# Hybrid layers: masked attention, selective state-space scan, dense and routed expert feed-forwards

A Trainium2 kernel in raw Bass, and a series of changes to it. Each change is traced through the code, then its result is given.

The kernel keeps the token array `X` in SBUF and passes it through attention, a routed expert feed-forward, a selective state-space layer, a dense feed-forward and a second routed feed-forward. Each engine has its own instruction stream, and named semaphores carry every dependency between streams, with `Chain` counting steps inside one engine. In the scan, work goes in groups of 512 tokens and N states: the scalar and vector engines scale the transposed `du` by `B_T`, the tensor engine transposes the product into `decay_ps`, and the vector engine scans it. The tensor engine then sums the states in `bank[0]` and `bank[1]`, while `bank[2]` and `bank[3]` carry the `du` transposes and `bank[3]` also the output of `y_of`. Loops of the scan are unrolled, and waits such as `c_scaled_last`, `c_uT` and `c_gated` decide when a bank may be written again.

## The inputs

The reference program's inputs, by name, type and shape:

~~~text
L0_attn_a_input_data: float32 [16, 256, 128]
L0_attn_a_qk: float32 [128, 128]
L0_attn_a_ov: float32 [128, 128]
L0_attn_b_ln1_g: float32 [128]
L0_attn_b_ln1_b: float32 [128]
L0_attn_b_w_in: float32 [128, 512]
L0_attn_b_w_conv: float32 [256, 4]
L0_attn_b_b_conv: float32 [256]
L0_attn_b_w_xproj: float32 [256, 96]
L0_attn_b_w_dt: float32 [64, 256]
L0_attn_b_b_dt: float32 [256]
L0_attn_b_A_log: float32 [256, 16]
L0_attn_b_Dp: float32 [256]
L0_attn_b_w_out: float32 [256, 128]
L0_attn_b_ln2_g: float32 [128]
L0_attn_b_ln2_b: float32 [128]
L0_attn_b_w_ff1: float32 [128, 512]
L0_attn_b_b_ff1: float32 [512]
L0_attn_b_w_ff2: float32 [512, 128]
L0_attn_b_b_ff2: float32 [128]
L0_ffn_Wg: float32 [128, 8]
L0_ffn_W1: float32 [8, 128, 256]
L0_ffn_W2: float32 [8, 256, 128]
~~~

## The kernel

This version passes the check below. Parts that the changes do not touch are left out, as marked.

~~~python
from contextlib import ExitStack
import concourse.bass as bass
from concourse import mybir
P = 128
ALU = mybir.AluOpType
ACT = mybir.ActivationFunctionType
AX = mybir.AxisListType.X
F32 = mybir.dt.float32
BF16 = mybir.dt.bfloat16
I32 = mybir.dt.int32
EPS = 1e-5
MASKED = -1e30
DIGITS = 15
class Chain:
    def __init__(self, eng, sem):
        self.eng, self.sem = eng, sem
        self.base, self.i, self.per, self.trips, self.k = 0, None, 0, 0, 0
    def loop(self, i, per, trips):
        self.base += self.k
        self.i, self.per, self.trips, self.k = i, per, trips, 0
    def end(self):
        assert self.k == self.per, (self.k, self.per)
        self.base += self.per * self.trips
        self.i, self.k = None, 0
    def step(self, ins):
        ins.then_inc(self.sem, 1)
        self.k += 1
    def wait(self):
        at = self.base + self.k
        self.eng.wait_ge(self.sem, at if self.i is None else self.i * self.per + at)
    def link(self, ins):
        self.step(ins)
        self.wait()
def hybrid_kernel(nc, x_in, qk, ov, ln1_g, ln1_b, w_in, w_conv, b_conv, w_xproj, w_dt, b_dt, A_log, Dp, w_out,
                  ln2_g, ln2_b, w_ff1, b_ff1, w_ff2, b_ff2, Wg, W1, W2, out, normed_rows, routed_out):
    B, S, D = x_in.shape
    T = B * S
    NT = T // P
    E = Wg.shape[1]
    F = W1.shape[2]
    FC = F // P
    CAP = max(1, T // E)
    RT = (T + E * (P - 1)) // P
    DI, TAPS = w_conv.shape
    NB = DI // P
    N = A_log.shape[1]
    R = w_dt.shape[0]
    FF = w_ff1.shape[1]
    FFC = FF // P
    G = 512
    NG = T // G
    GT = G // P
    GB = G // S
    PAD = TAPS - 1
    SP_ = S + PAD
    PR = R + 2 * N
    R8 = 8
    LOW = 6
    assert NT * E == 256 and RT % 6 == 3 and FF == 2 * DI and TAPS == GT and S == 2 * P
    with ExitStack() as ctx:
        def sb(name, shape, dt=F32):
            return ctx.enter_context(nc.sbuf_tensor(name, shape, dt))
        def sem(name):
            return ctx.enter_context(nc.semaphore(name))
        bank = [ctx.enter_context(nc.psum_tensor(f"bank{k}", [P, 512], F32)) for k in range(4)]
        decay_ps = ctx.enter_context(nc.psum_tensor("decay_ps", [P, 2, NB, G], F32))
        bank += [decay_ps[:, s, b, :] for s in range(2) for b in range(NB)]
        bank = [b[:, :] for b in bank]
        X = sb("X", [P, NT, D])
# ... lines 70 to 77 left out
        XN = r_zs[:, 0, :].rearrange("p (j d) -> p j d", j=NT)
# ... lines 79 to 83 left out
        Y = r_zs[:, 1, :].rearrange("p (j d) -> p j d", j=NT)
        XA = r_delta[:, 0, :].rearrange("p (j d) -> p j d", j=NT)
# ... lines 86 to 91 left out
        def carve(at, *shape):
            n = 1
            for k in shape:
                n *= k
            names = " ".join("abcd"[:len(shape)])
            v = work[:, at:at + n]
            if len(shape) > 1:
                v = v.rearrange(f"p ({names}) -> p {names}", **dict(zip("abcd", shape)))
            return v
        xn_a = carve(0, 2, 2, P)
        xT_a = carve(512, 2, S)
        uv_a = carve(1024, 2, 512)
        sc_a = carve(2048, 2, 384)
        pr_a = carve(2816, 2, 384)
        pT_a = carve(3584, 2, 384)
        xs = carve(0, 2, GT, P)
        xsT = carve(1024, 2, G)
        pe = carve(2048, E, NT)
        prob = carve(2304, E, NT)
        fA = carve(2560, E, NT)
        fB = carve(2816, E * NT // 2).bitcast(BF16).rearrange("p (e j) -> p e j", e=E)
        above = carve(2944, E * NT // 2).bitcast(BF16).rearrange("p (e j) -> p e j", e=E)
        fC = carve(3072, E, NT)
        incl = carve(3328, E, NT)
# ... lines 116 to 174 left out
        factor = sb("factor", [P, 2, NT])
        offset = sb("offset", [P, 2, NT])
        rs, nmr, rs2, nmr2 = factor[:, 0], offset[:, 0], factor[:, 1], offset[:, 1]
        nmax = sb("nmax", [P, 2, 2])
        psum_e = sb("psum_e", [P, 2, 2])
        rinv = sb("rinv", [P, 2, 2])
        Wg_s = sb("Wg_s", [P, E])
        g1, b1 = sb("g1", [P, 1]), sb("b1", [P, 1])
        g2, b2 = sb("g2", [P, 1]), sb("b2", [P, 1])
        win_s = sb("win_s", [P, 2 * DI])
        wfold = sb("wfold", [P, TAPS, DI])
        dBuT1 = sb("dBuT1", [P, GT, DI])
        dBuT = [wfold, dBuT1]
        duT = sb("duT", [P, 2, GT - 1, DI])
        C_bc2 = sb("C_bc2", [P, 2, G])
        C_bc = [C_bc2[:, 0], C_bc2[:, 1], win_s[:, :]]
        B_T = sb("B_T", [P, NT, N])
# ... lines 192 to 205 left out
        wff2_s = wff[:, 1].rearrange("p (c d) -> p c d", c=FFC)
        yT = wff[:, :, :].rearrange("p a (k d) -> p (a k) d", d=DI)
        bff1_s = sb("bff1_s", [P, FFC])
        bff2_s = sb("bff2_s", [P, D])
        ones_row = sb("ones_row", [1, P])
        s_first_const = sem("s_first_const")
        s_const = sem("s_const")
        s_ff = sem("s_ff")
        s_tables = sem("s_tables")
        s_passed = sem("s_passed")
        s_x = [sem(f"s_x{q}") for q in range(4)]
        s_attn_w = sem("s_attn_w")
        s_weights = sem("s_weights")
        s_experts = [sem(f"s_experts{n}") for n in range(2)]
        v_chain, a_chain, g_chain = sem("v_chain"), sem("a_chain"), sem("g_chain")
        a_xn = sem("a_xn")
# ... lines 222 to 234 left out
        class Turn:
            def __init__(self, tag):
                self.xs = sem(f"{tag}_xs")
                self.ps = sem(f"{tag}_ps")
                self.xT = sem(f"{tag}_xT")
        class Ffn:
            def __init__(self, l):
                self.ahead = (0, 1)[l]
                self.turn = Turn(f"f{l}")
                self.logits = sem(f"f{l}_logits")
                self.shifted = sem(f"f{l}_shifted")
                self.exps = sem(f"f{l}_exps")
                self.to_turn = sem(f"f{l}_to_turn")
                self.turned = sem(f"f{l}_turned")
                self.flags = sem(f"f{l}_flags")
                self.counts = sem(f"f{l}_counts")
                self.routed = sem(f"f{l}_routed")
                self.kept = sem(f"f{l}_kept")
                self.hot_tile = sem(f"f{l}_hot_tile")
                self.tile_ids = sem(f"f{l}_tile_ids")
                self.hot_place = sem(f"f{l}_hot_place")
                self.source_ps = sem(f"f{l}_source_ps")
                self.source = sem(f"f{l}_source")
                self.loaded = [sem(f"f{l}_loaded{u}") for u in range(2)]
                self.x_ps = sem(f"f{l}_x_ps")
                self.x = sem(f"f{l}_x")
                self.h_ps = sem(f"f{l}_h_ps")
                self.h = sem(f"f{l}_h")
                self.y_ps = sem(f"f{l}_y_ps")
                self.y = sem(f"f{l}_y")
                self.stored = sem(f"f{l}_stored")
                self.gathered = [sem(f"f{l}_gathered{g}") for g in range(NG)]
                self.added = sem(f"f{l}_added")
# ... lines 268 to 275 left out
        m_z_ps = sem("m_z_ps")
        m_z = sem("m_z")
        m_dt_ps = sem("m_dt_ps")
        m_dt = sem("m_dt")
        m_bt_ps = sem("m_bt_ps")
        m_bt = sem("m_bt")
        s_c_rows = [sem(f"s_c_rows{s}") for s in range(2)]
        m_raw_ps = sem("m_raw_ps")
        m_raw = sem("m_raw")
        m_soft = sem("m_soft")
        m_delta = sem("m_delta")
        m_du = sem("m_du")
        c_zero = sem("c_zero")
        c_uT_ps = sem("c_uT_ps")
        c_uT = sem("c_uT")
        c_scaled = sem("c_scaled")
        c_scaled_last = sem("c_scaled_last")
        c_dBu = sem("c_dBu")
        c_decay = sem("c_decay")
# ... lines 295 to 314 left out
        def col(v, axis=1):
            return v.unsqueeze(axis)
        def over_tiles(v):
            return col(v, 2).broadcast_to([P, E, NT])
        def over_experts(v):
            return col(v, 1).broadcast_to([P, E, NT])
        def by_tile(v):
            return v.rearrange("p e j -> p j e")
        c_rows = routed_out[0:N * T // D, :].rearrange("(n a) d -> n (a d)", n=N)
        STEPS = NG * N
        def tokens_of(g):
            return slice(g * G, (g + 1) * G)
        def rows(routed, i):
            return routed[bass.ds(i * (3 * P), 3 * P), :].rearrange("(k p) d -> p k d", p=P)
        def apart(eng, semaphore, value):
            eng.wait_ge(semaphore, value)
            eng.sem_inc(s_passed, 1)
        block = ctx.enter_context(nc.Block())
        N_WEIGHTS = 18
        X1_BANK = (3, 1)
        SUM_LAG = 3
        DU_TURNS = (9, 11, 13, 15)
        Y_LAG = 2
        Y_TURNS = (4, 6)
        GATES = (4, 6)
        FIRST = 1
        ATT_LOOP = (B - 4) // 2
        @block.sync
        def _(sp):
            for q in range(4):
                a, b = q * NT // 4, (q + 1) * NT // 4
                sp.dma_start(X[:, a:b, :], x_tiles[:, a:b, :]).then_inc(s_x[q], 16)
            sp.dma_start(qk_s[:, :], qk).then_inc(s_attn_w, 16)
            sp.dma_start(ov_s[:, :], ov).then_inc(s_attn_w, 16)
            def experts(n):
                sp.dma_start(W1s, W1.rearrange("e d f -> d e f")).then_inc(s_experts[n], 16)
                for c in range(FC):
                    sp.dma_start(W2s[:, :, c, :], W2[:, c * P:(c + 1) * P, :].rearrange("e p d -> p e d")).then_inc(
                        s_experts[n], 16)
            experts(0)
            def ld(dst, src):
                sp.dma_start(dst, src).then_inc(s_weights, 16)
            with nc.allow_non_contiguous_dma(reason="small weights"):
                ld(Wg_s[:, :], Wg)
                for v, w in ((g1, ln1_g), (b1, ln1_b), (g2, ln2_g), (b2, ln2_b)):
                    ld(v[:, :], w.rearrange("(p a) -> p a", a=1))
                ld(win_s[:, :], w_in)
                ld(wconv_row[0:1, :, :], w_conv.rearrange("(a c) k -> a k c", a=1))
                ld(wconv_s[:, :], w_conv[P:2 * P, :])
                ld(bconv_s[:, :], b_conv.rearrange("(b p) -> p b", p=P))
                ld(wx_s[:, :, :], w_xproj.rearrange("(b p) r -> p b r", p=P))
                ld(wdt_s[:, :], w_dt)
                ld(bdt_s[:, :], b_dt.rearrange("(b p) -> p b", p=P))
                ld(Aneg[:, :, :], A_log.rearrange("(b p) n -> p b n", p=P))
                ld(Dp_s[:, :], Dp.rearrange("(b p) -> p b", p=P))
                ld(wout_s[:, :, :], w_out.rearrange("(b p) d -> p b d", p=P))
                ld(bff1_s[:, :], b_ff1.rearrange("(c p) -> p c", p=P))
                ld(bff2_s[:, :], b_ff2.rearrange("(a d) -> a d", a=1).broadcast_to([P, D]))
            def keep_normed(f):
                sp.wait_ge(f.turn.xs, NG)
                sp.dma_start(normed_rows.rearrange("(j p) d -> p j d", p=P), XN).then_inc(f.kept, 16)
            def routed_tiles(f):
                def store(i):
                    sp.wait_ge(f.y, i + 2)
                    sp.dma_start(rows(routed_out, i), ry).then_inc(f.stored, 16)
                sp.sem_inc(f.stored, 16)
                with sp.Fori(0, RT // 3) as i:
                    store(i)
            keep_normed(ffn[0])
            routed_tiles(ffn[0])
            for g in range(NG):
                sp.wait_ge(m_dt, g + 1)
                sp.dma_start(c_rows[:, tokens_of(g)], proj[R + N:PR, g % 2]).then_inc(s_c_rows[g % 2], 16)
            for s in range(2):
                sp.wait_ge(s_c_rows[s], 16 * NG // 2)
            for m in range(STEPS):
                g, n = m // N, m % N
                if m > 2:
                    sp.wait_ge(c_hC, m - 2)
                sp.dma_start(C_bc[m % 3], c_rows[n:n + 1, tokens_of(g)].broadcast_to([P, G])).then_inc(s_C[m % 3], 16)
            sp.wait_ge(c_yd, 2 * NG)
            sp.dma_start(wff1_s, w_ff1).then_inc(s_ff, 16)
            sp.dma_start(wff2_s, w_ff2.rearrange("(c p) d -> p c d", p=P)).then_inc(s_ff, 16)
            experts(1)
            keep_normed(ffn[1])
            routed_tiles(ffn[1])
            for g in range(NG):
                a, b = g * GT, (g + 1) * GT
                sp.wait_ge(ffn[1].added, g + 1)
                sp.dma_start(out_tiles[:, a:b, :], X[:, a:b, :]).then_inc(s_out, 16)
            sp.wait_ge(s_out, 16 * NG)
        @block.gpsimd
        def _(pool):
            ch = Chain(pool, g_chain)
            def slot_tables():
                pool.iota(places, [[1, P], [0, R8]], base=0, channel_multiplier=0,
                          allow_small_or_imprecise_dtypes=True).then_inc(s_tables, 1)
                pool.iota(tiles_k, [[1, RT], [0, R8]], base=0, channel_multiplier=0,
                          allow_small_or_imprecise_dtypes=True).then_inc(s_tables, 1)
            ch.step(pool.memset(ident[:, :], 0.0))
            ch.link(pool.memset(mask[:, :], 0.0))
            ch.step(pool.affine_select(out=ident[:, :], in_=ident[:, :], compare_op=ALU.not_equal, fill=1.0, base=0,
                                       pattern=[[-1, P]], channel_multiplier=1))
            ch.link(pool.affine_select(out=mask[:, P:S], in_=mask[:, P:S], compare_op=ALU.is_ge, fill=MASKED, base=0,
                                       pattern=[[-1, P]], channel_multiplier=1))
            pool.sem_inc(s_first_const, 1)
            ch.step(pool.memset(not_before_b[:, :], -1.0))
            ch.step(pool.memset(resets[:, :, :], 1.0))
# ... lines 423 to 484 left out
        def _(act):
            ch = Chain(act, a_chain)
            A = nc.scalar.activation
            act.preload_act_table(ACT.Exp)
            def attend(n, c=0):
                s = (n + c) % 2 if isinstance(n, int) else c % 2
                def has(k):
                    return not isinstance(n, int) or 0 <= n + c + k < B
                if has(-1):
                    act.wait_ge(a_pT_ps, n + c)
                    A(pT_a[:, 1 - s], bank[7 - s][:, 0:384], ACT.Copy).then_inc(a_pT, 1)
                if has(0):
                    act.wait_ge(a_max, (n * 2) + (2 * c + 2))
                    A(pr_a[:, s, 0:P], sc_a[:, s, 0:P], ACT.Exp, scale=-1.0, bias=nmax[:, s, 0:1],
                      accum_out=psum_e[:, s, 0:1])
                    A(pr_a[:, s, P:P + S], sc_a[:, s, P:P + S], ACT.Exp, scale=-1.0, bias=nmax[:, s, 1:2],
                      accum_out=psum_e[:, s, 1:2]).then_inc(a_exp, 1)
                if has(1):
                    act.wait_ge(a_uv_ps, n + (c + 2))
                    A(uv_a[:, 1 - s, 0:S], bank[3 - s][:, 0:S], ACT.Copy).then_inc(a_uv, 1)
                    A(uv_a[:, 1 - s, S:2 * S], bank[3 - s][:, S:2 * S], ACT.Copy)
            for n in range(-1, FIRST):
                attend(n)
            with act.Fori(0, ATT_LOOP) as i:
                for c in range(2):
                    attend(i * 2, FIRST + c)
            for n in range(FIRST + 2 * ATT_LOOP, B + 1):
                attend(n)
            def normed_tokens(f):
                for g in range(NG):
                    if g > 1:
                        act.wait_ge(f.logits, g - 1)
                    act.wait_ge(f.turn.ps, g + 1)
                    A(xsT[:, g % 2], bank[g % 4], ACT.Copy).then_inc(f.turn.xT, 1)
            def route_ffn(f):
                act.wait_ge(f.shifted, 1)
                A(pe, pe, ACT.Exp).then_inc(f.exps, 1)
                act.wait_ge(f.hot_tile, 1)
                A(tile_ids[:, 0], hot_tile, ACT.Copy, scale=rows_p[:, 0:1]).then_inc(f.tile_ids, 1)
                act.preload_act_table(ACT.Gelu)
                def tiles(i):
                    for s in range(3):
                        act.wait_ge(f.h_ps, i * 3 + (s + 1))
                        A(rhT[:, s], bank[s][:, 0:F], ACT.Gelu).then_inc(f.h, 1)
                with act.Fori(0, RT // 3) as i:
                    tiles(i)
            normed_tokens(ffn[0])
# ... lines 532 to 536 left out
            def second_block(g):
                act.wait_ge(m_conv, g + 1)
                A(xm[:, 1, g * G:(g + 1) * G], conv_sum[:, g % 2], ACT.Silu, bias=bconv_s[:, 1:2]).then_inc(m_x1, 1)
            for g in range(NG):
# ... lines 541 to 545 left out
                act.wait_ge(m_x1_ps, g + 1)
                A(conv_sum[:, g % 2], bank[X1_BANK[g % 2]], ACT.Copy, scale=wconv_s[:, PAD:TAPS]).then_inc(m_taps, 1)
                act.wait_ge(m_z_ps, g + 1)
                for b in range(NB):
# ... lines 550 to 568 left out
                    A(ln_part[s], ln_part[s], ACT.Ln, bias=one_c[:, 0:1]).then_inc(m_soft, 1)
            ch.end()
            act.wait_ge(m_bt, NG)
            act.wait_ge(m_delta, NG + 2)
            def turned_du(g, k):
                act.wait_ge(c_uT_ps, g * GT + (k + 1))
                A(duT[:, g % 2, k], bank[3][:, 0:DI], ACT.Copy).then_inc(c_uT, 1)
            def turned_y(g):
                act.wait_ge(c_y, (g + 1) * N)
                if g > 0:
                    act.wait_ge(c_yd, NB * g)
                A(yT[:, 0:2], bank[0].rearrange("p (k d) -> p k d", k=2), ACT.Copy)
                A(yT[:, 2:4], bank[1].rearrange("p (k d) -> p k d", k=2), ACT.Copy).then_inc(c_yT, 1)
            def scaled(m):
                g, n = m // N, m % N
                if m > 1:
                    act.wait_ge(c_dBu, m - 1)
                if n == 0:
                    act.wait_ge(c_uT, (g + 1) * (GT - 1))
                for k in range(GT - 1):
                    last = A(dBuT[m % 2][:, k, :], duT[:, g % 2, k], ACT.Copy, scale=B_T[:, g * GT + k, n:n + 1])
                last.then_inc(c_scaled, 1)
# ... lines 591 to 610 left out
            with act.Fori(0, NG // 2) as i:
                for s in range(2):
                    if s == 0:
                        act.wait_ge(c_gated, NB * NG)
                    apart(act, p_xa, i * 2 + (s + 1))
                    A(ygs[:, s], xm[:, :, bass.ds(i * (2 * G) + s * G, G)], ACT.Copy).then_inc(p_yg, 1)
                    for q in range(GT):
                        j = i * (2 * GT) + (s * GT + q)
                        last = A(XA[:, bass.ds(j, 1), :], X[:, bass.ds(j, 1), :], ACT.Identity,
                                 scale=rs[:, bass.ds(j, 1)], bias=nmr[:, bass.ds(j, 1)])
                    last.then_inc(p_xl, 1)
            act.preload_act_table(ACT.Gelu_apprx_tanh)
            f = ffn[1]
            def hidden(g):
                for c in range(FFC):
                    act.wait_ge(d_h_ps, g * FFC + (c + 1))
                    A(hT[:, c], bank[2 + c], ACT.Gelu_apprx_tanh, bias=bff1_s[:, c:c + 1]).then_inc(d_h, 1)
            def normed_group(g):
                act.wait_ge(f.logits, g + 1)
                act.wait_ge(f.turn.ps, g + 2)
                A(xsT[:, 1], bank[6], ACT.Copy).then_inc(f.turn.xT, 1)
            act.sem_inc(f.logits, 1)
            hidden(0)
            with act.Fori(0, NG - 1) as g:
                hidden(g + 1)
                normed_group(g)
            normed_group(NG - 1)
            route_ffn(ffn[1])
        @block.vector
        def _(dve):
            V = nc.vector
            ch = Chain(dve, v_chain)
            FACTOR_STEPS = 18
            def norm_factors(at=slice(0, NT), n=NT, twice=False):
                st, k = stats[:, at, :], 2 if twice else 1
                mean, var = mean2[:, at], var4[:, at]
                v, t, r, o = (x[:, 0:k, at] for x in (vv, t32, factor, offset))
# ... lines 648 to 664 left out
            def one(tile, j):
                return tile[:, bass.ds(j, 1), :].rearrange("p a d -> p (a d)")
            def tile_stats(tile, j):
                return V.bn_stats(one(stats, j), one(tile, j))
            def normed(dst, src, j, r, m):
                return V.tensor_scalar(dst, one(src, j), r[:, bass.ds(j, 1)], m[:, bass.ds(j, 1)], ALU.mult, ALU.add)
# ... lines 671 to 677 left out
            def attend(n, c=0):
                s = (n + c) % 2 if isinstance(n, int) else c % 2
                r = 1 - s
                def has(k):
                    return not isinstance(n, int) or 0 <= n + c + k < B
                if has(0):
                    apart(dve, a_sc_ps, n + (c + 1))
                    V.tensor_tensor_reduce(sc_a[:, s, 0:P], bank[4 + s][:, 0:P], mask[:, P:S], -1.0 / D ** 0.5,
                                           3e38, ALU.add, ALU.min, nmax[:, s, 0:1]).then_inc(a_max, 1)
                    V.tensor_tensor_reduce(sc_a[:, s, P:P + S], bank[4 + s][:, P:P + S], mask[:, :], -1.0 / D ** 0.5,
                                           3e38, ALU.add, ALU.min, nmax[:, s, 1:2]).then_inc(a_max, 1)
                if has(2):
                    dve.wait_ge(a_xT_ps, n + (c + 3))
                    V.tensor_copy(xT_a[:, s], bank[s][:, 0:S]).then_inc(a_xT, 1)
                if has(3):
                    for k in range(2):
                        last = normed(xn_a[:, r, k, :], X, n * 2 + (2 * (c + 3) + k), rs, nmr)
                    last.then_inc(a_xn, 1)
                if has(-1):
                    dve.wait_ge(a_exp, n + c)
                    ch.link(V.reciprocal(rinv[:, r], psum_e[:, r]))
                    dve.wait_ge(a_out_ps, n + c)
                    for k in range(2):
                        xt = one(X, n * 2 + (2 * (c - 1) + k))
                        last = V.scalar_tensor_tensor(out=xt, in0=bank[4 + r][:, k * P:(k + 1) * P],
                                                      scalar=rinv[:, r, k:k + 1], in1=xt, op0=ALU.mult, op1=ALU.add)
                        if k == 0:
                            ch.step(last)
                    last.then_inc(a_fin, 1)
                    apart(dve, a_fin, n + (c + 2))
                    for k in range(2):
                        ch.step(tile_stats(X, n * 2 + (2 * (c - 1) + k)))
# ... lines 710 to 720 left out
            def normed_tokens(f):
                norm_factors()
                for g in range(NG):
                    for j in range(g * GT, (g + 1) * GT):
                        last = normed(XN[:, j, :], X, j, rs, nmr)
                    last.then_inc(f.turn.xs, 1)
            def route_ffn(f, n):
                logits = bank[7][:, 0:E * NT].rearrange("p (e j) -> p e j", e=E)
                dve.wait_ge(f.logits, NG + f.ahead)
                ch.link(V.tensor_reduce(tl, by_tile(logits), AX, ALU.max))
                V.tensor_tensor(pe, logits, over_experts(tl), ALU.subtract).then_inc(f.shifted, 1)
                dve.wait_ge(f.exps, 1)
                ch.link(V.tensor_reduce(tl, by_tile(pe), AX, ALU.add))
                ch.link(V.reciprocal(tl, tl))
                V.tensor_tensor(prob, pe, over_experts(tl), ALU.mult).then_inc(f.to_turn, 1)
# ... lines 736 to 739 left out
                def three(v):
                    return v.broadcast_to([P, 3])
# ... lines 742 to 782 left out
                def totals_scan():
                    return V.tensor_tensor_scan(incl.rearrange("p e j -> p (e j)"),
                                                resets[:, :, :].rearrange("p e j -> p (e j)"), bank[1][:, 0:E * NT],
                                                0.0, ALU.mult, ALU.add)
# ... lines 787 to 822 left out
                def each(v):
                    return col(v.rearrange("p (q r) -> p q r", r=R8), 2).broadcast_to([P, *eights])
# ... lines 825 to 880 left out
            def joined(g):
                gathered_group(ffn[0], g)
                for j in range(g * GT, (g + 1) * GT):
                    ch.step(tile_stats(X, j))
                ch.wait()
            def factors(g, n):
                norm_factors(slice(g * GT, (g + n) * GT), n * GT, twice=True)
            def normed_group(g):
                for q in range(GT):
                    last = normed(xs[:, 0, q, :], X, g * GT + q, rs2, nmr2)
                last.then_inc(m_turn.xs, 1)
            def turned_group(g):
                dve.wait_ge(m_turn.ps, g + 1)
                V.tensor_scalar(xaT[:, g * GB:(g + 1) * GB, PAD:SP_], bank[0].rearrange("p (q t) -> p q t", q=GB),
                                g1[:, 0:1], b1[:, 0:1], ALU.mult, ALU.add).then_inc(m_turn.xT, 1)
            def later_taps(g):
                acc = conv_sum[:, g % 2].rearrange("p (q t) -> p q t", q=GB)
# ... lines 898 to 925 left out
            later_taps(NG - 1)
            def projected(g):
                dve.wait_ge(m_dt_ps, g + 1)
                if g > 1:
                    dve.wait_ge(m_raw_ps, g - 1)
                    dve.wait_ge(m_bt_ps, g - 1)
                    dve.wait_ge(s_c_rows[g % 2], 16 * (g // 2))
                V.tensor_copy(proj[0:PR, g % 2], bank[g % 2][0:PR, :]).then_inc(m_dt, 1)
            def soft(g):
                at = tokens_of(g)
                dve.wait_ge(m_bt_ps, g + 1)
                V.tensor_copy(B_T[:, g * GT:(g + 1) * GT, :],
                              bank[2 + g % 2][:, 0:GT * PR].rearrange("p (q r) -> p q r", r=PR)[:, :, R:R + N]).then_inc(
                                  m_bt, 1)
                dve.wait_ge(m_soft, g + 1)
                V.tensor_tensor(delta[:, :, at], pos_part[g % 2], ln_part[g % 2], ALU.add).then_inc(m_delta, 1)
                dve.wait_ge(m_delta, g + 3)
                V.tensor_tensor(du[:, :, at], delta[:, :, at], xm[:, :, at], ALU.mult).then_inc(m_du, 1)
            for g in range(NG):
                projected(g)
                if g > 0:
                    soft(g - 1)
            soft(NG - 1)
            V.memset(decay[:, :, :, 0:G:S], 0.0).then_inc(c_zero, 1)
            for s in range(2):
                dve.wait_ge(s_c_rows[s], 16 * NG // 2)
            def scaled_last(m):
                g, n = m // N, m % N
                if n == 0:
                    dve.wait_ge(c_uT_ps, (g + 1) * GT)
                V.tensor_scalar(dBuT[m % 2][:, GT - 1, :], bank[2][:, 0:DI],
                                B_T[:, g * GT + GT - 1, n:n + 1], None, ALU.mult).then_inc(c_scaled_last, 1)
            def scan(m):
                dve.wait_ge(c_dBu, m + 1)
                dve.wait_ge(c_decay, m + 1)
                if m > 3:
                    dve.wait_ge(c_y, m - 3)
                V.tensor_tensor_scan(h[:, m % 4].rearrange("p b t -> p (b t)"),
                                     decay[:, m % 2].rearrange("p b t -> p (b t)"),
                                     decay_ps[:, m % 2].rearrange("p b t -> p (b t)"), 0.0, ALU.mult,
                                     ALU.add).then_inc(c_h, 1)
            def gated(g, b):
                dve.wait_ge(c_yd, NB * g + (b + 1))
                V.tensor_tensor(xm[:, b, tokens_of(g)], bank[3], zs[:, b, tokens_of(g)], ALU.mult).then_inc(c_gated, 1)
            dve.wait_ge(m_bt, NG)
            for m in range(2):
# ... lines 972 to 994 left out
            def normed_group(g):
                for q in range(GT):
                    last = normed(xs[:, 0, q, :], XA, g * GT + q, rs, nmr)
                last.then_inc(d_turn.xs, 1)
            def turned_group(g):
                dve.wait_ge(d_turn.ps, g + 1)
                V.tensor_scalar(xsT[:, 0], bank[0], g2[:, 0:1], b2[:, 0:1], ALU.mult, ALU.add).then_inc(
                    d_turn.xT, 1)
            f = ffn[1]
# ... lines 1004 to 1035 left out
        def _(pe_):
# ... lines 1037 to 1040 left out
            def attend(n, c=0):
                s = (n + c) % 2 if isinstance(n, int) else c % 2
                r = 1 - s
                def has(k):
                    return not isinstance(n, int) or 0 <= n + c + k < B
                if has(-1):
                    pe_.wait_ge(a_exp, n + c)
                    for k in range(3):
                        last = tr(bank[6 + r][:, k * P:(k + 1) * P], pr_a[:, r, k * P:(k + 1) * P], ident[:, :])
                    last.then_inc(a_pT_ps, 1)
                if has(2):
                    pe_.wait_ge(a_xn, n + (c + 3))
                    for k in range(2):
                        last = tr(bank[s][:, k * P:(k + 1) * P], xn_a[:, s, k, :], ident[:, :])
                    last.then_inc(a_xT_ps, 1)
                if has(0):
                    pe_.wait_ge(a_uv, n + (c + 1))
                    pe_.wait_ge(a_fin, n + (c + 1))
                    mm(bank[4 + s][:, 0:P], uv_a[:, s, 0:P], xT_a[:, s, 0:P], start=True, stop=True)
                    mm(bank[4 + s][:, P:P + S], uv_a[:, s, P:S], xT_a[:, s, :], start=True,
                       stop=True).then_inc(a_sc_ps, 1)
                if has(-1):
                    pe_.wait_ge(a_pT, n + c)
                    v = [uv_a[:, r, S + k * P:S + (k + 1) * P] for k in range(2)]
                    mm(bank[4 + r][:, 0:P], pT_a[:, r, 0:P], v[0], start=True, stop=True)
                    mm(bank[4 + r][:, P:S], pT_a[:, r, P:2 * P], v[0], start=True, stop=False)
                    mm(bank[4 + r][:, P:S], pT_a[:, r, 2 * P:3 * P], v[1], start=False,
                       stop=True).then_inc(a_out_ps, 1)
                if has(1):
                    pe_.wait_ge(a_xT, n + (c + 2))
                    mm(bank[2 + r][:, 0:S], qk_s[:, :], xT_a[:, r], start=True, stop=True)
                    for k in range(2):
                        last = mm(bank[2 + r][:, S + k * P:S + (k + 1) * P], xT_a[:, r, k * P:(k + 1) * P],
                                  ov_s[:, :], start=True, stop=True)
                    last.then_inc(a_uv_ps, 1)
            for n in range(-2, FIRST):
                attend(n)
            with pe_.Fori(0, ATT_LOOP) as i:
                for c in range(2):
                    attend(i * 2, FIRST + c)
            for n in range(FIRST + 2 * ATT_LOOP, B + 1):
                attend(n)
            pe_.wait_ge(s_const, 1)
            pe_.wait_ge(s_weights, 16 * (N_WEIGHTS - 1))
            def logits_of(j, xT):
                o = bank[7][:, 0:E * NT].rearrange("p (e j) -> p e j", e=E)[:, :, bass.ds(j, 1)]
                return mm(o.rearrange("p e a -> p (e a)"), xT, Wg_s[:, :], start=True, stop=True)
            def normed_tokens(f):
                def turned_group(g):
                    pe_.wait_ge(f.turn.xs, g + 1)
                    if g > 3:
                        pe_.wait_ge(f.turn.xT, g - 3)
                    for q in range(GT):
                        last = tr(bank[g % 4][:, q * P:(q + 1) * P], XN[:, g * GT + q, :], ident[:, :])
                    last.then_inc(f.turn.ps, 1)
                def logits(g):
                    pe_.wait_ge(f.turn.xT, g + 1)
                    for q in range(GT):
                        last = logits_of(g * GT + q, xsT[:, g % 2, q * P:(q + 1) * P])
                    last.then_inc(f.logits, 1)
                for g in range(NG):
                    turned_group(g)
                    if g > 0:
                        logits(g - 1)
                logits(NG - 1)
            def route_ffn(f, n):
                pe_.wait_ge(f.to_turn, 1)
                for h in range(2):
                    last = tr(bank[4][:, h * P:(h + 1) * P],
                              prob.rearrange("p e (j h) -> p h (e j)", h=2)[:, h], ident[:, :])
                last.then_inc(f.turned, 1)
                for k in range(DIGITS):
                    pe_.wait_ge(f.flags, k + 1)
                    mm(bank[3][:, 0:3], same_expert[:, :], n_reached[:, :], start=True, stop=True).then_inc(
                        f.counts, 1)
                pe_.wait_ge(f.to_turn, 2)
                tr(bank[4][:, 0:P], thr_row, ident[:, :]).then_inc(f.turned, 1)
                flags = flag_b[:, :, :].rearrange("p e j -> p (e j)")
                pe_.wait_ge(f.flags, DIGITS + 1)
                mm(bank[1][:, 0:E * NT], ones_b[:, :], flags, start=True, stop=True)
                mm(bank[0][:, 0:E * NT], not_before_b[:, :], flags, start=True, stop=False).then_inc(f.counts, 1)
                pe_.wait_ge(f.flags, DIGITS + 2)
                mm(bank[0][:, 0:E * NT], ones_b[:, :], over_tiles(cnt_b[:, :]), start=False, stop=True).then_inc(
                    f.counts, 1)
                pe_.wait_ge(f.flags, DIGITS + 3)
                mm(bank[1][:, 0:E * NT], ones_b[:, :], flags, start=True, stop=True)
                mm(bank[0][:, 0:E * NT], not_before_b[:, :], flags, start=True, stop=True).then_inc(f.counts, 1)
                pe_.wait_ge(f.tile_ids, 2)
                for j in range(NT):
# ... lines 1130 to 1138 left out
                def turned_tiles(m, u):
                    pe_.wait_ge(f.loaded[u], m * 48 + 48)
                    for s in range(3):
                        last = tr(bank[6][:, s * P:(s + 1) * P], xin[:, u, s, :], ident[:, :])
                    last.then_inc(f.x_ps, 1)
# ... lines 1144 to 1176 left out
            def turned_group(turn, g):
                pe_.wait_ge(turn.xs, g + 1)
                for q in range(GT):
                    last = tr(bank[0][:, q * P:(q + 1) * P], xs[:, 0, q, :], ident[:, :])
                last.then_inc(turn.ps, 1)
            pe_.sem_inc(m_xc, 1)
            pe_.sem_inc(m_z, 1)
            def in_proj(g):
                seqs = slice(g * GB, (g + 1) * GB)
                pe_.wait_ge(m_turn.xT, g + 1)
                pe_.wait_ge(m_xc, g + 1)
                for k in range(TAPS):
# ... lines 1189 to 1234 left out
                to_raw(g)
                turned_bc(g)
            pe_.wait_ge(m_bt, NG)
            pe_.wait_ge(m_raw, NG + 2)
            def turned_du(g, k):
                pe_.wait_ge(m_du, g + 1)
                if k == GT - 1:
                    pe_.wait_ge(c_scaled_last, g * N)
                elif k > 0:
                    pe_.wait_ge(c_uT, g * (GT - 1) + k)
                elif g > 1:
                    pe_.wait_ge(c_gated, NB * (g - 1))
                for b in range(NB):
                    last = tr(bank[2 if k == GT - 1 else 3][:, b * P:(b + 1) * P],
                              du[:, b, g * G + k * P:g * G + (k + 1) * P], ident[:, :])
                last.then_inc(c_uT_ps, 1)
            def turned_dBu(m):
                pe_.wait_ge(c_scaled, m + 1)
                pe_.wait_ge(c_scaled_last, m + 1)
                if m > 1:
                    pe_.wait_ge(c_h, m - 1)
                for k in range(GT):
                    for b in range(NB):
                        last = tr(decay_ps[:, m % 2, b, k * P:(k + 1) * P], dBuT[m % 2][:, k, b * P:(b + 1) * P],
                                  ident[:, :])
                last.then_inc(c_dBu, 1)
            def summed(m):
                g, n = m // N, m % N
                pe_.wait_ge(c_hC, m + 1)
                if n == 0 and g > 0:
                    pe_.wait_ge(c_yT, g)
                for k in range(GT):
                    for b in range(NB):
                        at = k % 2 * DI + b * P
                        last = mm(bank[k // 2][:, at:at + P], h[:, m % 4, b, k * P:(k + 1) * P], ident[:, :],
                                  start=(n == 0 and at == 0), stop=(n == N - 1), is_transpose=True,
                                  skip_group_check=True)
                last.then_inc(c_y, 1)
            def y_of(g, b):
                pe_.wait_ge(c_yT, g + 1)
                if b == 0:
                    pe_.wait_ge(c_uT, (GT - 1) * min(g + 2, NG))
                else:
                    pe_.wait_ge(c_gated, NB * g + b)
                mm(bank[3], diagD[:, b, :], xm[:, b, tokens_of(g)], start=True, stop=False, skip_group_check=True)
                for k in range(GT):
                    last = mm(bank[3][:, k * P:(k + 1) * P], yT[:, k, b * P:(b + 1) * P], ident[:, :], start=False,
                              stop=True, is_transpose=True, skip_group_check=True)
                last.then_inc(c_yd, 1)
            for k in range(GT):
                turned_du(0, k)
            for m in range(STEPS + SUM_LAG):
                g, n = m // N, m % N
                if m < STEPS:
                    turned_dBu(m)
                if g + 1 < NG and n in DU_TURNS:
                    turned_du(g + 1, DU_TURNS.index(n))
                if m >= SUM_LAG:
                    summed(m - SUM_LAG)
                if 0 < g < NG and n in Y_TURNS:
                    y_of(g - 1, Y_TURNS.index(n))
            for b in range(NB):
                y_of(NG - 1, b)
            for s in range(2):
                pe_.sem_inc(p_xa, 1)
            with pe_.Fori(0, NG // 2) as i:
                for s in range(2):
                    pe_.wait_ge(p_yg, i * 2 + (s + 1))
# ... lines 1303 to 1308 left out
            def dense(g, more, behind):
                pe_.wait_ge(d_turn.xT, g + 1)
                for c in range(FFC):
                    mm(bank[2 + c], wff1_s[:, c * P:(c + 1) * P], xsT[:, 0], start=True,
# ... lines 1313 to 1327 left out
            def normed_group(g):
                pe_.wait_ge(ffn[1].turn.xs, g + 1)
                for q in range(GT):
                    last = tr(bank[6][:, q * P:(q + 1) * P], XN[:, g * GT + q, :], ident[:, :])
                last.then_inc(ffn[1].turn.ps, 1)
            def logits(g):
                pe_.wait_ge(ffn[1].turn.xT, g + 1)
                for q in range(GT):
                    last = logits_of(g * GT + q, xsT[:, 1, q * P:(q + 1) * P])
                last.then_inc(ffn[1].logits, 1)
            pe_.sem_inc(ffn[1].turn.ps, 1)
            pe_.wait_ge(s_ff, 32)
            turned_group(d_turn, 0)
            dense(0, True, 0)
            dense(1, True, 1)
# ... lines 1343 to 1349 left out
_INS = ["L0_attn_a_input_data", "L0_attn_a_qk", "L0_attn_a_ov", "L0_attn_b_ln1_g", "L0_attn_b_ln1_b",
# ... lines 1351 to 1354 left out
def kernel(**inputs):
# ... lines 1356 to 1361 left out
    for name in _INS:
        a = _np.ascontiguousarray(inputs[name])
        arrays[f"in_{name}"] = a
        args.append(nc.dram_tensor(f"in_{name}", a.shape, _mybir.dt.from_np(a.dtype), kind="ExternalInput").ap())
# ... lines 1366 to 1368 left out
    args.append(nc.dram_tensor("out_0", shape, _mybir.dt.float32, kind="ExternalOutput").ap())
    for name, n in (("normed_rows", tokens), ("routed_out", rows)):
        args.append(nc.dram_tensor(name, (n, shape[2]), _mybir.dt.float32, kind="Internal").ap())
# ... lines 1372 to 1375 left out
~~~

## The check

Each version is built for the chip and then run in the instruction-level simulator with its race detector on. The run must end, and the outputs must be finite and agree with the reference within bounds. A version can fail by a data race (a PSUM bank conflict among them), a semaphore race, a deadlock, NaN or inf, wrong values, a read of memory that it has not written, or a refusal by the build. The simulator fills memory that was never written with NaN and refuses most reads of bytes that still belong to an earlier tile.

## Change 1, to the kernel above

~~~diff
--- before.py
+++ after.py
@@ -333,7 +333,7 @@
         N_WEIGHTS = 18
         X1_BANK = (3, 1)
         SUM_LAG = 3
-        DU_TURNS = (9, 11, 13, 15)
+        DU_TURNS = (6, 8, 10, 12)
         Y_LAG = 2
         Y_TURNS = (4, 6)
         GATES = (4, 6)
@@ -572,7 +572,7 @@
             act.wait_ge(m_delta, NG + 2)
             def turned_du(g, k):
                 act.wait_ge(c_uT_ps, g * GT + (k + 1))
-                A(duT[:, g % 2, k], bank[3][:, 0:DI], ACT.Copy).then_inc(c_uT, 1)
+                A(duT[:, g % 2, k], bank[2][:, g % 2 * DI:(g % 2 + 1) * DI], ACT.Copy).then_inc(c_uT, 1)
             def turned_y(g):
                 act.wait_ge(c_y, (g + 1) * N)
                 if g > 0:
@@ -953,7 +953,7 @@
                 g, n = m // N, m % N
                 if n == 0:
                     dve.wait_ge(c_uT_ps, (g + 1) * GT)
-                V.tensor_scalar(dBuT[m % 2][:, GT - 1, :], bank[2][:, 0:DI],
+                V.tensor_scalar(dBuT[m % 2][:, GT - 1, :], bank[2][:, g % 2 * DI:(g % 2 + 1) * DI],
                                 B_T[:, g * GT + GT - 1, n:n + 1], None, ALU.mult).then_inc(c_scaled_last, 1)
             def scan(m):
                 dve.wait_ge(c_dBu, m + 1)
@@ -1238,14 +1238,12 @@
             pe_.wait_ge(m_raw, NG + 2)
             def turned_du(g, k):
                 pe_.wait_ge(m_du, g + 1)
-                if k == GT - 1:
-                    pe_.wait_ge(c_scaled_last, g * N)
-                elif k > 0:
+                if k > 0:
                     pe_.wait_ge(c_uT, g * (GT - 1) + k)
                 elif g > 1:
-                    pe_.wait_ge(c_gated, NB * (g - 1))
+                    pe_.wait_ge(c_scaled_last, (g - 1) * N)
                 for b in range(NB):
-                    last = tr(bank[2 if k == GT - 1 else 3][:, b * P:(b + 1) * P],
+                    last = tr(bank[2][:, g % 2 * DI + b * P:g % 2 * DI + (b + 1) * P],
                               du[:, b, g * G + k * P:g * G + (k + 1) * P], ident[:, :])
                 last.then_inc(c_uT_ps, 1)
             def turned_dBu(m):
@@ -1272,9 +1270,7 @@
                 last.then_inc(c_y, 1)
             def y_of(g, b):
                 pe_.wait_ge(c_yT, g + 1)
-                if b == 0:
-                    pe_.wait_ge(c_uT, (GT - 1) * min(g + 2, NG))
-                else:
+                if NB * g + b > 0:
                     pe_.wait_ge(c_gated, NB * g + b)
                 mm(bank[3], diagD[:, b, :], xm[:, b, tokens_of(g)], start=True, stop=False, skip_group_check=True)
                 for k in range(GT):
@@ -1287,10 +1283,10 @@
                 g, n = m // N, m % N
                 if m < STEPS:
                     turned_dBu(m)
+                if m >= SUM_LAG:
+                    summed(m - SUM_LAG)
                 if g + 1 < NG and n in DU_TURNS:
                     turned_du(g + 1, DU_TURNS.index(n))
-                if m >= SUM_LAG:
-                    summed(m - SUM_LAG)
                 if 0 < g < NG and n in Y_TURNS:
                     y_of(g - 1, Y_TURNS.index(n))
             for b in range(NB):
~~~

The change moves all du transposes into alternating halves of bank[2], shifts DU_TURNS earlier, issues summed before turned_du, and replaces the c_uT wait in y_of with one on c_gated. Two things are to be checked: whether turned_du's writes to bank[2] are kept apart from the reads by scaled_last and the duT copies, and whether y_of finds bank[3] free under its new wait.

`C_bc` uses `win_s[:, :]`, 2 * DI columns wide, as a row of G = 512, so DI is 256 and NB is 2. Group 0's transposes land in `bank[2]` columns 0:256, and `scaled_last(m)` reads them at every step of group 0. At m = 6 the tensor engine issues `turned_du(1, 0)` into columns 256:512. With k = 0 and g = 1 neither `if k > 0:` nor `elif g > 1:` applies, so only `m_du` is awaited.

The newest `c_scaled_last` count it has passed is 7, in `turned_dBu(6)`, which covers `scaled_last(0)` to `scaled_last(6)`. `scaled_last(7)` has no wait of its own, since n is 7, and nothing orders its read against that write. The Trainium skill's page "PSUM — Partial Sum Buffer" makes this a collision per bank and quadrant, disjoint columns included. The scalar engine's later copies from `bank[2]` face the same reads, but only after this write.

`bank[3]` now serves `y_of` alone in the scan. `c_gated` at NB * g + b covers every earlier `gated` read, so that place holds. The fault is in `bank[2]`.

Verdict: it fails with a data race.

Result: the version failed with a data race.

~~~text
PsumBankConflict: PSUM bank conflict (core 0): PE WRITE(bank2) and the earlier DVE READ(bank2) both use PSUM bank 2, partitions 0-31, and nothing orders them: the earlier instruction is DVE instruction #773 and engine PE is only synchronized with DVE instructions through #771. Two engines may not access one 2048-byte PSUM bank within the same 32-partition quadrant at the same time, reads included and whether or not their bytes overlap (here partitions 0-127 on DVE and 0-127 on PE): the bank is one single-ported RAM per partition and the hardware does not arbitrate. On trn2 the NEFF runs to completion and NRT reports TRAINIUM_NC_ERROR_TYPE_PSUM_COLLISION (NRT_EXEC_COMPLETED_WITH_ERR, code 1004), a colliding read can return corrupted data and a colliding Activation or DVE write is mostly dropped; measured for every pairing of a PE write, an Activation read or write and a DVE read or write in one block, clean across quadrants and across banks. Order the two with a semaphore wait, or put them on different banks. (neuron-cc's scheduler fences such pairs, in a pass concourse does not run; Tile serializes the accesses to each PSUM bank.)
[cut]
~~~

## Change 2, to the kernel above

~~~diff
--- before.py
+++ after.py
@@ -1272,9 +1272,7 @@
                 last.then_inc(c_y, 1)
             def y_of(g, b):
                 pe_.wait_ge(c_yT, g + 1)
-                if b == 0:
-                    pe_.wait_ge(c_uT, (GT - 1) * min(g + 2, NG))
-                else:
+                if NB * g + b > 0:
                     pe_.wait_ge(c_gated, NB * g + b)
                 mm(bank[3], diagD[:, b, :], xm[:, b, tokens_of(g)], start=True, stop=False, skip_group_check=True)
                 for k in range(GT):
~~~

The change makes every y_of call except the first wait on c_gated, and removes the c_uT wait that the b == 0 calls had. Two things are to be checked: whether the scalar engine's duT copies out of bank[3] are still ordered before y_of overwrites it, and whether every c_gated count awaited is reached without depending on that same y_of.

The copies out of `bank[3]` for group g + 1 raise `c_uT` to 3 * (g + 2). On the scalar engine `scaled(m)` with n == 0 waits for exactly that count before it raises `c_scaled`. The tensor engine's `turned_dBu(m)` at m = (g + 1) * N waits for `c_scaled` at m + 1. `y_of(g, 0)` is issued in that same group at n = 4, or after the loop for the last group, so all the copies are done before it writes. For `y_of(0, 0)` this covers the six copies of groups 0 and 1.

With NB = 2, `y_of(g, 0)` for g > 0 awaits `c_gated` at 2 * g. That count comes from `gated(g - 1, 1)`, whose one wait is `c_yd` at 2 * g, raised by `y_of(g - 1, 1)` earlier in the same stream. For g below NG - 1, `turned_du(g + 1, 0)` has already awaited 2 * g at n = 9 of group g. For the last group, `y_of(NG - 2, 1)` was issued inside the loop at n = 6. The b == 1 wait is unchanged. No circle closes.

Verdict: it passes the check.

Result: the version passed the check.

## Change 3, to the kernel above

~~~diff
--- before.py
+++ after.py
@@ -953,7 +953,7 @@
                 g, n = m // N, m % N
                 if n == 0:
                     dve.wait_ge(c_uT_ps, (g + 1) * GT)
-                V.tensor_scalar(dBuT[m % 2][:, GT - 1, :], bank[2][:, 0:DI],
+                V.tensor_scalar(dBuT[m % 2][:, GT - 1, :], bank[2][:, g % 2 * DI:(g % 2 + 1) * DI],
                                 B_T[:, g * GT + GT - 1, n:n + 1], None, ALU.mult).then_inc(c_scaled_last, 1)
             def scan(m):
                 dve.wait_ge(c_dBu, m + 1)
~~~

The change has scaled_last take its input from the half of bank[2] selected by the parity of g, where it took columns 0:DI before. Two things are to be checked: whether those columns hold the k == GT - 1 du transpose of the same g for every g, and whether turned_du's c_scaled_last wait still protects them until their last read.

The writer is `turned_du(g, GT - 1)` on the tensor engine. Its two transposes go to `bank[2]` at `b * P:(b + 1) * P`, columns 0:128 and 128:256, whatever g is. DI is 256, because `win_s[:, :]` of 2 * DI columns doubles as a G = 512 row in `C_bc`. The reader now takes `g % 2 * DI:(g % 2 + 1) * DI`. For g = 0 that is 0:256, the right transpose. For g = 1, and every odd group after it, it is 256:512, where that transpose was never placed. The columns hold finite remains of earlier stages.

The wait in `turned_du` counts reads and not columns. `c_scaled_last` at g * N passes once all N reads of each earlier group have finished, and the read at n == 0 follows `c_uT_ps` at (g + 1) * GT. The bank is therefore never touched by both engines at once, and the race detector has nothing to report.

In odd groups tokens 384 to 511 get `B_T` times stale numbers in place of `du`. The scan carries them through `h` into the sums and the output.

Verdict: it gives wrong values.

Result: the version gave wrong values.

~~~text
output 0 (16, 256, 128): relative error 1.734e-01 (under 2e-2 is asked for); farthest at (15, 190, 40): 8.551753997802734 for -6.14627742767334
~~~
